# A change to a kernel

A Trainium2 kernel in raw Bass. Each change is traced through the code before it is run; then its result is given, and at the end why.

## The inputs

The reference program's inputs, by name, type and shape:

~~~text
x: float32 [3125, 256]
src: int32 [53125]
dst: int32 [53125]
edge_weight: float32 [53125]
L1_gnn_W_heads: float32 [8, 64, 256]
L1_gnn_b_heads: float32 [8, 64]
L1_gnn_a_heads: float32 [8, 128]
L1_gnn_g_heads: float32 [8, 64]
L1_gnn_beta_heads: float32 [8, 64]
L1_gnn_W_out: float32 [256, 512]
L1_gnn_b_out: float32 [256]
L1_gnn_a_out: float32 [512]
L1_gnn_g_out: float32 [256]
L1_gnn_beta_out: float32 [256]
~~~

## The kernel

This version passes the check below. Parts that the changes do not touch are left out, as marked.

~~~python
import concourse.bass as bass
from concourse import mybir
from contextlib import ExitStack
F32 = mybir.dt.float32
I32 = mybir.dt.int32
BF16 = mybir.dt.bfloat16
FP16 = mybir.dt.float16
U16 = mybir.dt.uint16
ALU = mybir.AluOpType
ACT = mybir.ActivationFunctionType
AX = mybir.AxisListType
P = 128
N = 3125
C = 256
HALF = C // 2
E = 53125
HEADS, D = 8, 64
HD = HEADS * D
T = -(-N // P)
LAST = N - (T - 1) * P
COLS = 420
FULL = E // COLS
TAIL = E - FULL * COLS
GP = 2
GROUPS = (E + T * (GP * P - 1)) // (GP * P)
CHUNKS = GROUPS * GP
QUAD = 4
QUADS = CHUNKS // QUAD
UNROLL = 4
SLOTS = UNROLL * QUAD
TILE_AT = 4
ROUNDS = CHUNKS // SLOTS
W1 = HD + HEADS
W2 = C + 1
BATCH = 10
BATCHES = COLS // BATCH
CUT = (0, 14 * SLOTS, CHUNKS)
WIDEST = max(CUT[1], CHUNKS - CUT[1])
SPREAD = 52
RING = 2
FIELDS = 6 * P
SLOT_W = BATCH * (FIELDS + WIDEST) // 2
BLOCK = 5
EPS = 1e-5
ALPHA = 0.2
assert CHUNKS % SLOTS == 0 and CHUNKS <= 512 and P * COLS >= E and FULL < P and COLS % BATCH == 0
assert SLOT_W <= 12 * HD and T % BLOCK == 0 and all(c % 2 == 0 for c in CUT)
def build(nc, x, src, dst, edge_weight, W_heads, b_heads, a_heads, g_heads, beta_heads,
          W_out, b_out, a_out, g_out, beta_out, out):
    ctx = ExitStack()
    with ctx:
        def sb(name, shape, dt=F32):
            return ctx.enter_context(nc.sbuf_tensor(name, shape, dt))
        def sem(name):
            return ctx.enter_context(nc.semaphore(name))
        ctx.enter_context(nc.allow_non_contiguous_dma(reason="small weight vectors"))
        bank = [ctx.enter_context(nc.psum_tensor(f"bank{i}", [P, 512], F32)) for i in range(8)]
        table_a = nc.dram_tensor("table_a", (T * P, HALF), F32, kind="Internal").ap()
        table_b = nc.dram_tensor("table_b", (T * P, HALF), F32, kind="Internal").ap()
        table_1 = nc.dram_tensor("table_1", (T * P, W1), F32, kind="Internal").ap()
        table_2 = nc.dram_tensor("table_2", (T * P, W2), F32, kind="Internal").ap()
# ... lines 62 to 67 left out
        before = sb("before", [P, P])
        ones = sb("ones", [P, COLS])
        eps = sb("eps", [P, 1])
        scratch = sb("scratch", [P, 12 * HD])
        def carve(at, a, b):
            return scratch[:, at:at + a * b].rearrange("p (a b) -> p a b", a=a)
        in_tile = scratch[:, 0:T * COLS // 2].bitcast(BF16).rearrange("p (t c) -> p t c", t=T)
# ... lines 75 to 79 left out
        ohT = carve(8 * HD, 2, QUAD * P)
        featT = carve(10 * HD, 2, HD)
        off_by = carve(10 * HD, 2 * QUAD, P)
        scratch2 = sb("scratch2", [P, 7 * COLS])
        def row_of(n, width=COLS):
            return scratch2[:, n * COLS:n * COLS + width]
        lo_i, tile_f, pos, pos_i = row_of(0).bitcast(I32), row_of(1), row_of(2), row_of(3).bitcast(I32)
        rank = row_of(4, 2 * COLS).rearrange("p (a c) -> p a c", a=2)
        mask_now = row_of(6).bitcast(BF16).rearrange("p (a c) -> p a c", a=2)
        s_odd, s_node = row_of(4, WIDEST), row_of(5, WIDEST)
        iota_i = row_of(2, 512).bitcast(I32)
        stage = row_of(0, 2 * W1).rearrange("p (a c) -> p a c", a=2)
        at = 2 * W1
        head_mean = scratch2[:, at:at + T * HEADS].rearrange("p (t h) -> p t h", h=HEADS)
        head_var = scratch2[:, at + T * HEADS:at + 2 * T * HEADS].rearrange("p (t h) -> p t h", h=HEADS)
        xs = sb("xs", [P, T, C])
        work = sb("work", [P, T, HD])
        stats = sb("stats", [P, T, 6])
        mv = sb("mv", [P, T, 2])
# ... lines 99 to 101 left out
        acc = {"S": work[:, :, C:C + HALF + 1], "D": work[:, :, 0:HALF + 1]}
# ... lines 103 to 107 left out
        def pairs(row, dt):
            return given[:, row, :].bitcast(dt).rearrange("p (c two) -> p c two", two=2)
# ... lines 110 to 124 left out
        sort_ring = sb("sort_ring", [P, BATCH * FIELDS // 2])
        def ring_field(slot, f, dt=BF16):
            a = (scratch if slot == 0 else sort_ring)[:, f * BATCH * P // 2:(f + 1) * BATCH * P // 2]
            return a.bitcast(dt).rearrange("p (j c) -> p j c", c=P)
        oh_lane = [ring_field(r, 0) for r in range(RING)]
        oh_w = [[ring_field(r, 1 + f) for f in range(3)] for r in range(RING)]
        oh_i2 = [ring_field(r, 4) for r in range(RING)]
        oh_i1 = [ring_field(r, 5, FP16) for r in range(RING)]
        s_lo = {o: sb(f"s_lo_{o}", [P, CHUNKS]) for o in "SD"}
        s_idx = {o: sb(f"s_idx_{o}", [P, CHUNKS], I32) for o in "SD"}
        s_w = {o: sb(f"s_w_{o}", [P, CHUNKS]) for o in "SD"}
        rdeg = sb("rdeg", [P, T, 1])
        rows_near = sb("rows_near", [P, SLOTS // 2, W1])
        rows_far = given[:, :, :].rearrange("p a c -> p (a c)")[:, 0:SLOTS // 2 * W1].rearrange("p (a c) -> p a c", c=W1)
        rows0 = rows_near[:, :, :].rearrange("p a c -> p (a c)")[:, 0:SLOTS * (HALF + 1)].rearrange("p (a c) -> p a c", c=HALF + 1)
        chunk_rows = rows_near[:, :, :].rearrange("p a c -> p (a c)")[:, SLOTS * (HALF + 1):SLOTS * (HALF + 1) + BATCH * WIDEST // 2]
        oh_chunk = [a.bitcast(BF16).rearrange("p (j c) -> p j c", c=WIDEST) for a in (scratch[:, BATCH * FIELDS // 2:SLOT_W], chunk_rows)]
        def row_slots(a, n):
            return (rows_near if a < SLOTS // 2 else rows_far)[:, a % (SLOTS // 2):a % (SLOTS // 2) + n, :]
        oh = sb("oh", [P, SLOTS, P])
        oh_flat = oh[:, :, :].rearrange("p a c -> p (a c)")
        wh = oh_flat[:, 0:4 * C].rearrange("p (k c) -> p k c", c=C)
        wo = oh_flat[:, 4 * C:4 * C + 2 * HD].rearrange("p (k c) -> p k c", c=HD)
        score = sb("score", [P, 2, QUAD * HEADS])
        lrelu = sb("lrelu", [P, 2, QUAD * HEADS])
# ... lines 150 to 171 left out
        rows_scaled = sem("rows_scaled")
# ... lines 173 to 190 left out
        edges_sorted = sem("edges_sorted")
        stats_ready = sem("stats_ready")
        moments_ready = sem("moments_ready")
        std_ready = sem("std_ready")
        nb_ready = sem("nb_ready")
        normed = sem("normed")
        tab_ab = sem("tab_ab")
        tab_1 = [sem(f"tab_1{i}") for i in range(2)]
        tab_2 = [sem(f"tab_2{i}") for i in range(2)]
        gathered = [sem(f"gathered{i}") for i in range(SLOTS)]
        chunks_summed = sem("chunks_summed")
        oh_ready = {o: sem(f"oh_ready_{o}") for o in "SD12"}
        sum_ready = {o: sem(f"sum_ready_{o}") for o in "12"}
        sum_free = {o: sem(f"sum_free_{o}") for o in "SD12"}
        ohT_psum = {o: sem(f"ohT_psum_{o}") for o in "12"}
        ohT_ready = {o: sem(f"ohT_ready_{o}") for o in "12"}
        ssrc_ready = {o: sem(f"ssrc_ready_{o}") for o in "12"}
        off_made = {o: sem(f"off_made_{o}") for o in "12"}
        z_ready = {o: sem(f"z_ready_{o}") for o in "12"}
# ... lines 210 to 228 left out
        def batch_after(step):
            return (step + 1) * BATCHES // SPREAD - 1 if step < SPREAD and (step + 1) * BATCHES // SPREAD > step * BATCHES // SPREAD else None
        def part_beside(phase, step):
            if phase == 0 and step >= CUT[1] // QUAD:
                return 2, "D", 0, batch_after(step - CUT[1] // QUAD)
            return (1, "S", 1, batch_after(step)) if phase == 0 else (3, "D", 1, batch_after(step))
        def tile_numbers(engine, o, at, n):
            return nc.values_load_multi_w_load_instructions(
                group_tile[o][0:1, bass.ds(at, n)], engines=[engine], min_val=0, max_val=T - 1,
                skip_runtime_bounds_check_because="clamped to T - 1 when made")[1]
        block = ctx.enter_context(nc.Block())
        @block.sync
        def _(sp):
            sp.wait_ge(q_pad, 3)
            for k, d, a in (("src", src, nat["src"]), ("dst", dst, nat["dst"]), ("w", edge_weight, nat_w)):
                sp.dma_start(a[0:FULL, :], d[0:FULL * COLS].rearrange("(p c) -> p c", c=COLS)).then_inc(q_edges[k], 16)
                sp.dma_start(a[FULL:FULL + 1, 0:TAIL], d[FULL * COLS:E][None, :]).then_inc(q_edges[k], 16)
            sp.wait_ge(pad_row, 1)
            sp.dma_start(xs[:, 0:T - 1, :], x[0:(T - 1) * P, :].rearrange("(t p) c -> p t c", p=P)).then_inc(q_x, 16)
# ... lines 248 to 259 left out
            for table, half in ((table_a, 0), (table_b, 1)):
                sp.dma_start(table.rearrange("(t p) c -> p t c", p=P),
                             work[:, :, half * HALF:(half + 1) * HALF]).then_inc(tab_ab, 16)
            sp.wait_ge(edges_sorted, 4)
            sp.dma_start(bias["1"], b_heads.rearrange("h d -> (h d)").partition_broadcast(P)).then_inc(q_gains, 16)
# ... lines 265 to 269 left out
            for o, table, width, landed in (("1", table_1, W1, tab_1), ("2", table_2, W2, tab_2)):
                for t in range(T):
                    sp.wait_ge(dense_dve[o], t + 1)
                    sp.dma_start(table[t * P:(t + 1) * P, :], stage[:, t % 2, 0:width]).then_inc(landed[t % 2], 16)
            for t in range(T):
                n = P if t < T - 1 else LAST
                sp.wait_ge(final_ready, t + 1)
                sp.dma_start(out[t * P:t * P + n, :], final[0:n, t % 4, :]).then_inc(q_out[t % 4], 16)
            for k in range(4):
                sp.wait_ge(q_out[k], 16 * ((T + 3 - k) // 4))
        @block.gpsimd
        def _(pool):
            nc.gpsimd.iota(iota_i[:, :], pattern=[[1, 512]], base=0, channel_multiplier=0).then_inc(iota_made, 1)
            nc.gpsimd.iota(row_i[:, :], pattern=[[0, 1]], base=0, channel_multiplier=1).then_inc(iota_made, 1)
            nc.gpsimd.memset(xs[:, T - 1, :], 0.0).then_inc(pad_row, 1)
            nc.gpsimd.memset(work[:, :, C:HD], 0.0).then_inc(acc_zeroed, 1)
            def gather(table, to, order, c):
                nc.gpsimd.indirect_dma_start(
                    out=to, out_offset=None, in_=table[:, :],
                    in_offset=bass.IndirectOffsetOnAxis(ap=s_idx[order][:, c:c + 1], axis=0),
                ).then_inc(gathered[c % SLOTS], 16)
            def gather_layer0(phase, order, table):
                for c in range(CHUNKS):
                    if c in CUT:
                        pool.wait_ge(edges_sorted, phase * 2 + CUT.index(c) + 1)
                    pool.wait_ge(chunks_summed, phase * CHUNKS + c + 1)
                    gather(table, rows0[:, c % SLOTS, 0:HALF], order, c)
            def gather_layer1(o, table, width):
                for c in range(CHUNKS):
                    if c >= SLOTS and o == "1":
                        pool.wait_ge(msg_ready[o], c + 1 - SLOTS)
                    elif c >= SLOTS:
                        pool.wait_ge(sum_ready[o], (c - SLOTS) // GP + 1)
                    gather(table, row_slots(c % SLOTS, 1)[:, 0, 0:width], "S", c)
            linked = [0]
            def link(ins):
                linked[0] += 1
                ins.then_inc(pool_chain, 1)
                pool.wait_ge(pool_chain, linked[0])
            g = nc.gpsimd
            def both(a):
                return a.unsqueeze(2).to_broadcast([P, COLS, 2])
            def weight_parts():
                a, b = given[:, 10, :], given[:, 11, :]
                link(g.tensor_copy(w_part[0], both(nat_w[:, :])))
                link(g.tensor_copy(a, w_part[0][:, :, 0]))
                link(g.tensor_tensor(a, nat_w[:, :], a, ALU.subtract))
                link(g.tensor_copy(w_part[1], both(a)))
                link(g.tensor_copy(b, w_part[1][:, :, 0]))
                link(g.tensor_tensor(b, a, b, ALU.subtract))
                link(g.tensor_copy(w_part[2], both(b)))
            def index_fields(o, n):
                pool.wait_ge(bits_made, n)
                g.tensor_copy(half_index[o], both(bits[0]))
                link(g.tensor_tensor(bits[1], bits[1], bits[2], ALU.add))
                g.tensor_scalar(odd_and_lo[o], bits[1], 1.0, None, ALU.add).then_inc(fields_made, 1)
            pool.wait_ge(q_edges["w"], 32)
            weight_parts()
            index_fields("S", 1)
            index_fields("D", 2)
            pool.wait_ge(tab_ab, 32)
            nc.gpsimd.memset(acc["D"], 0.0).then_inc(acc_zeroed, 1)
            gather_layer0(0, "S", table_a)
            gather_layer0(1, "D", table_b)
            def clear(o, t, width):
                pool.wait_ge(featT_psum[o], t + 1)
                nc.gpsimd.memset(work[:, t, 0:width], 0.0).then_inc(acc_cleared, 1)
            for t in range(T):
                clear("1", t, HD)
            pool.wait_ge(tab_1[0], 16 * ((T + 1) // 2))
            pool.wait_ge(tab_1[1], 16 * (T // 2))
            gather_layer1("1", table_1, W1)
            pool.wait_ge(q_gains, 16 * 6)
            for t in range(T):
                pool.wait_ge(head_sum, t + 1)
                y = work[:, t, :].rearrange("p (h d) -> p h d", h=HEADS)
                nc.gpsimd.tensor_tensor(y, y, head_mean[:, t, :].unsqueeze(2).to_broadcast([P, HEADS, D]), ALU.subtract).then_inc(centred, 1)
            LAG = 4
            for t in range(T + LAG):
                if t < T:
                    pool.wait_ge(scaled, t + 1)
                    nc.gpsimd.tensor_tensor(work[:, t, :], work[:, t, :], gh[:, :], ALU.mult).then_inc(gained, 1)
                if t >= LAG:
                    clear("2", t - LAG, C)
            pool.wait_ge(tab_2[0], 16 * ((T + 1) // 2))
            pool.wait_ge(tab_2[1], 16 * (T // 2))
            gather_layer1("2", table_2, W2)
            for t in range(T):
                pool.wait_ge(scaled, T + t + 1)
                nc.gpsimd.tensor_tensor(work[:, t, 0:C], work[:, t, 0:C], betao[:, :], ALU.add).then_inc(offset_added, 1)
        @block.scalar
        def _(act):
            def place_fields(part, o, b):
                n = part * BATCHES + b
                act.wait_ge(lane_ready, n + 1)
                for j in range(BATCH):
                    c = b * BATCH + j
                    last = nc.scalar.activation(oh_i2[n % RING][:, j, :], oh_lane[n % RING][:, j, :], ACT.Copy,
                                                scale=odd_and_lo[o][:, c:c + 1])
                last.then_inc(fields_ready, 1)
            def scale_rows(o, phase, q):
                for k in range(QUAD):
                    c, slot = q * QUAD + k, (q * QUAD + k) % SLOTS
                    act.wait_ge(gathered[slot], 16 * (phase * ROUNDS + c // SLOTS + 1))
                    nc.scalar.activation(rows0[:, slot, 0:HALF], rows0[:, slot, 0:HALF], ACT.Copy,
                                         scale=s_w[o][:, c:c + 1]).then_inc(rows_scaled, 1)
            def normalise(t):
                nc.scalar.activation(norm[:, bass.ds(t, 1), :].rearrange("p t c -> p (t c)"), xs[:, bass.ds(t, 1), :].rearrange("p t c -> p (t c)"),
                                     ACT.Relu, bias=nbias[:, bass.ds(t, 1)], scale=rstd[:, bass.ds(t, 1)]).then_inc(normed, 1)
            act.wait_ge(pe_chain, 1)
            for m in range(2):
                nc.scalar.copy(whT[:, m, :], bank[m][:, :])
                nc.scalar.copy(woT[:, 2 * m:2 * m + 2, 0:C], bank[2 + m][:, :].rearrange("p (k c) -> p k c", k=2))
            nc.scalar.copy(ahT[:, :, :].rearrange("p k c -> p (k c)"), bank[4][:, 0:32])
            nc.scalar.copy(woT[:, :, C:C + 2], bank[4][:, 32:40].rearrange("p (k c) -> p k c", c=2))
            nc.scalar.copy(bah[0:1, :], bank[5][0:1, 0:16])
            nc.scalar.copy(bao[0:1, :], bank[5][0:1, 16:18]).then_inc(w_evac, 1)
            act.wait_ge(fields_made, 1)
            for b in range(BATCHES):
                if b == 15:
                    act.wait_ge(moments_ready, T)
                    nc.scalar.activation(rstd[:, :], mv[:, :, 1], ACT.Sqrt, bias=eps[:, :]).then_inc(std_ready, 1)
                    act.wait_ge(nb_ready, 1)
                for t in range(2 * (b - 16), min(T, 2 * (b - 15))) if b >= 16 else ():
                    normalise(t)
                place_fields(0, "S", b)
            for o, phase in (("S", 0), ("D", 1)):
                act.wait_ge(fields_made, 2)
                for q in range(QUADS):
                    scale_rows(o, phase, q)
# ... lines 400 to 402 left out
            def evacuate_features(o, t, nk):
                act.wait_ge(featT_psum[o], t + 1)
                if t >= 2:
                    act.wait_ge(dense_psum[o], t - 1)
                nc.scalar.copy(featT[:, t % 2, 0:nk], bank[t % 2][:, 0:nk]).then_inc(featT_ready[o], 1)
            for b in range(1, T // BLOCK + 2):
                if b <= T // BLOCK:
                    act.wait_ge(moments_ready, T + b * BLOCK)
                    nc.scalar.activation(rstd[:, (b - 1) * BLOCK:b * BLOCK], mv[:, (b - 1) * BLOCK:b * BLOCK, 1], ACT.Sqrt,
                                         bias=eps[:, :]).then_inc(std_ready, 1)
                    act.wait_ge(nb_ready, 1 + b)
                for t in range((b - 1) * BLOCK, b * BLOCK):
                    if b <= T // BLOCK:
# ... lines 416 to 418 left out
            def attend(o):
                heads = HEADS if o == "1" else 1
                def one_hots(q, u):
                    side = u % 2 * QUAD
                    if not isinstance(q, int) or q >= 2:
                        act.wait_ge(oh_ready[o], q - 1)
                    for k in range(QUAD):
                        last = nc.scalar.activation(off_by[:, side + k, :], iota_f[:, 0:P], ACT.Abs, scale=-1.0,
                                                    bias=s_lo["S"][:, bass.ds(q * QUAD + k, 1)])
                    last.then_inc(off_made[o], 1)
                    act.wait_ge(off_made[o], q + 1)
                    nc.scalar.activation(oh[:, u % UNROLL * QUAD:(u % UNROLL + 1) * QUAD, :], off_by[:, side:side + QUAD, :], ACT.Relu,
                                         scale=-1.0, bias=ones[:, 0:1]).then_inc(oh_ready[o], 1)
                def transposed(q, u):
                    act.wait_ge(ohT_psum[o], q + 1)
                    nc.scalar.activation(ohT[:, u % 2, :], bank[u % 2][:, :], ACT.Copy).then_inc(ohT_ready[o], 1)
                def weights(q, u):
                    act.wait_ge(lrelu_ready[o], q + 1)
                    nc.scalar.activation(e_att[:, u % 2, 0:QUAD * heads], lrelu[:, u % 2, 0:QUAD * heads], ACT.Exp,
                                         scale=-1.0).then_inc(e_ready[o], 1)
                def turn(i):
                    for u in range(UNROLL):
                        q = i * UNROLL + u
                        if not isinstance(i, int) or q + 1 < QUADS:
                            weights(i * UNROLL + (u + 1), u + 1)
                        if not isinstance(i, int) or q + 2 < QUADS:
                            transposed(i * UNROLL + (u + 2), u)
                        if not isinstance(i, int) or q + 3 < QUADS:
                            if not isinstance(i, int) or q >= 1:
                                act.wait_ge(sum_ready[o], i * (2 * UNROLL) + 2 * u)
                            one_hots(i * UNROLL + (u + 3), u + 3)
# ... lines 450 to 459 left out
            def elu_exponential(n, slot, y):
                e = neg_exp[:, slot, 0:y.shape[-1]]
                act.wait_ge(offset_added, n + 1)
                if n >= 2:
                    act.wait_ge(z_done, n - 1)
                nc.scalar.activation(e, y, ACT.Relu, scale=-1.0).then_inc(act_chain, 1)
                act.wait_ge(act_chain, n + 1)
                nc.scalar.activation(e, e, ACT.Exp, scale=-1.0).then_inc(exp_ready, 1)
# ... lines 468 to 484 left out
            for t in range(T + 2):
                if t < T:
                    act.wait_ge(gained, T + t + 1)
                    nc.scalar.activation(work[:, t, 0:C], work[:, t, 0:C], ACT.Copy, scale=rstd[:, t:t + 1]).then_inc(scaled, 1)
                if t >= 2:
                    elu_exponential(T + t - 2, (T + t) % 2, work[:, t - 2, 0:C])
        @block.tensor
        def _(pe):
            def prefix(n):
                pe.wait_ge(counted, T * (n + 1))
                nc.tensor.matmul(bank[6][:, 0:T], before[:, :], count[:, :], start=True, stop=True)
                nc.tensor.matmul(bank[7][:, 0:T], ones[:, 0:P], count[:, :], start=True, stop=True).then_inc(offsets, 1)
                pe.wait_ge(tiles_found, n + 1)
                for j in range(2):
                    last = nc.tensor.matmul(bank[7][0:1, (2 + j) * P:(3 + j) * P], tile_of[:, j:j + 1], ident[:, :],
                                            start=True, stop=True)
                last.then_inc(tiles_in_row, 1)
            pe.wait_ge(consts_made, 1)
            prefix(0)
            pe.wait_ge(q_weights, 16 * 9)
            for k in range(4):
                for m in range(2):
# ... lines 507 to 526 left out
            def place(part, h, b):
                n, at, to = part * BATCHES + b, CUT[h], CUT[h + 1]
                if b == 0 and part >= 2:
                    pe.wait_ge(edges_sorted, part - 1)
                pe.wait_ge(col_ready, n + 1)
                pe.wait_ge(fields_ready, n + 1)
                for j in range(BATCH):
                    start, stop = b == 0 and j == 0, b == BATCHES - 1 and j == BATCH - 1
                    chunks = oh_chunk[n % RING][:, j, 0:to - at]
                    for f in range(3):
                        nc.tensor.matmul(bank[0][:, at:to], oh_w[n % RING][f][:, j, :], chunks, start=start and f == 0, stop=stop and f == 2)
                    nc.tensor.matmul(bank[1][:, at:to], oh_i1[n % RING][:, j, :], chunks, start=start, stop=stop)
                    last = nc.tensor.matmul(bank[2][:, at:to], oh_i2[n % RING][:, j, :], chunks, start=start, stop=stop)
                last.then_inc(col_free, 1)
            def sum_rows(o, phase, q):
                pe.wait_ge(oh_ready[o], q + 1)
                for k in range(QUAD):
                    c = q * QUAD + k
                    g, slot = c // GP, c % SLOTS
                    if k % GP == 0:
                        pe.wait_ge(sum_free[o], g + 1)
                    pe.wait_ge(rows_scaled, phase * CHUNKS + c + 1)
                    nc.tensor.matmul(bank[4 + g % 4][:, 0:HALF + 1], oh[:, slot, :], rows0[:, slot, :],
                                     start=(k % GP == 0), stop=(k % GP == GP - 1)).then_inc(chunks_summed, 1)
            pe.wait_ge(w_evac, 1)
            for b in range(BATCHES):
                place(0, 0, b)
                if b == 14:
                    prefix(1)
            for o, phase in (("S", 0), ("D", 1)):
                for q in range(QUADS):
                    sum_rows(o, phase, q)
                    part, po, h, b = part_beside(phase, q)
                    if b is not None:
                        place(part, h, b)
            def dense(o, nk, width, rhs, rhs_s, b_s, ns, feats_ready, feat):
                for t in range(T + 1):
                    if t < T:
                        feats_ready(t)
                        if t >= 2:
                            pe.wait_ge(featT_ready[o], t - 1)
                        for k in range(nk):
                            last = nc.tensor.transpose(bank[t % 2][:, k * P:(k + 1) * P], feat[:, t, k * P:(k + 1) * P], ident[:, :])
                        last.then_inc(featT_psum[o], 1)
                    if t >= 1:
                        u = t - 1
                        pe.wait_ge(featT_ready[o], u + 1)
                        if u >= 2:
                            pe.wait_ge(dense_dve[o], u - 1)
                        for k in range(nk):
                            last = nc.tensor.matmul(bank[2 + u % 2][:, 0:width], featT[:, u % 2, k * P:(k + 1) * P], rhs[:, k, :],
# ... lines 578 to 586 left out
            def attend(o):
                heads, width, s_src = (HEADS, HD, s_src1) if o == "1" else (1, C, s_src2)
                def transposed(q, u):
                    pe.wait_ge(oh_ready[o], q + 1)
                    for k in range(QUAD):
                        last = nc.tensor.transpose(bank[u % 2][:, k * P:(k + 1) * P], oh[:, u % UNROLL * QUAD + k, :], ident[:, :])
                    last.then_inc(ohT_psum[o], 1)
                def source_scores(q, u, tiles):
                    pe.wait_ge(ohT_ready[o], q + 1)
                    for k in range(QUAD):
                        last = nc.tensor.matmul(bank[2 + u % 2][:, k * heads:(k + 1) * heads], ohT[:, u % 2, k * P:(k + 1) * P],
                                                s_src[:, bass.ds(tiles[k // 2], 1), :].rearrange("p t h -> p (t h)"),
                                                start=True, stop=True)
                    last.then_inc(ssrc_ready[o], 1)
                def sums(q, u):
                    for k in range(QUAD):
                        if k % GP == 0:
                            pe.wait_ge(sum_free[o], q * 2 + (k // GP + 1))
                        pe.wait_ge(msg_ready[o], q * QUAD + (k + 1))
                        m = msg[:, u % 2 * QUAD + k, 0:width]
                        if o == "1":
# ... lines 608 to 614 left out
                def turn(i):
                    n = 2 * UNROLL if not isinstance(i, int) or i < ROUNDS - 1 else 2 * UNROLL - 2
                    tiles = tile_numbers(mybir.EngineType.PE, "S", i * (2 * UNROLL) + (TILE_AT + 2), n)
                    for u in range(UNROLL):
                        q = i * UNROLL + u
                        if not isinstance(i, int) or q + 1 < QUADS:
                            source_scores(i * UNROLL + (u + 1), u + 1, tiles[2 * u:2 * u + 2])
                        if not isinstance(i, int) or q + 2 < QUADS:
                            transposed(i * UNROLL + (u + 2), u + 2)
                        sums(q, u)
                transposed(0, 0)
                transposed(1, 1)
                source_scores(0, 0, tile_numbers(mybir.EngineType.PE, "S", TILE_AT, 2))
# ... lines 628 to 630 left out
                turn(ROUNDS - 1)
            dense("1", 2, HD, whT, ahT, bah, 2 * HEADS, lambda t: pe.wait_ge(normed, T + t + 1), norm)
            pe.wait_ge(dense_dve["1"], T)
            attend("1")
            dense("2", 4, C + 2, woT, None, bao, 2, lambda t: pe.wait_ge(z_done, t + 1), work)
            pe.wait_ge(dense_dve["2"], T)
            attend("2")
        @block.vector
        def _(dve):
            v = nc.vector
            linked = [0]
            def link(ins):
                linked[0] += 1
                ins.then_inc(dve_chain, 1)
                dve.wait_ge(dve_chain, linked[0])
# ... lines 646 to 657 left out
            link(v.tensor_scalar(pad_at[:, :], row_f[:, :], float(-FULL), 0.0, ALU.add, ALU.max))
            link(v.tensor_scalar(pad_at[:, :], pad_at[:, :], float(COLS), float(P * CHUNKS + 1), ALU.mult, ALU.add))
            v.tensor_copy(group_no[:, 0:1], row_f[:, :])
            v.tensor_scalar(group_no[:, 1:2], row_f[:, :], float(P), None, ALU.add)
            v.tensor_copy(iota_lane[:, :], iota_i[:, 0:P])
            v.tensor_copy(iota_chunk[:, :], iota_i[:, 0:CHUNKS])
            v.tensor_scalar(ident[:, :], iota_f[:, 0:P], row_f[:, :], None, ALU.is_equal)
            link(v.tensor_scalar(before[:, :], iota_f[:, 0:P], row_f[:, :], None, ALU.is_gt))
            dve.sem_inc(consts_made, 1)
            dve.sem_inc(chunks_summed, SLOTS)
            dve.sem_inc(col_free, RING)
            for o in "SD":
                dve.sem_inc(sum_free[o], 4)
            def tile_statistics(t):
                v.bn_stats(stats[:, bass.ds(t, 1), :].rearrange("p t c -> p (t c)"),
                           xs[:, bass.ds(t, 1), :].rearrange("p t c -> p (t c)")).then_inc(stats_ready, 1)
            def tile_moments(t, before):
                dve.wait_ge(stats_ready, t + (before + 1))
                v.bn_aggr(mv[:, t, :], stats[:, t, :]).then_inc(moments_ready, 1)
            def scales(n, a, b):
                dve.wait_ge(std_ready, n + 1)
                link(v.reciprocal(rstd[:, a:b], rstd[:, a:b]))
                v.scalar_tensor_tensor(out=nbias[:, a:b], in0=mv[:, a:b, 0], scalar=-1.0, in1=rstd[:, a:b],
                                       op0=ALU.mult, op1=ALU.mult).then_inc(nb_ready, 1)
            def at_t(a, t):
                return a[:, bass.ds(t, 1), :].rearrange("p t c -> p (t c)")
            def split_key(key):
                link(v.tensor_scalar(lo_i[:, :], key, 7, None, ALU.logical_shift_right))
                link(v.tensor_copy(tile_f[:, :], lo_i[:, :]))
            def index_bits(key, other):
                v.tensor_scalar(bits[0], other, 1, None, ALU.logical_shift_right)
                v.tensor_scalar(bits[1], other, 1, 7, ALU.bitwise_and, ALU.logical_shift_left)
                v.tensor_scalar(bits[2], key, P - 1, None, ALU.bitwise_and).then_inc(bits_made, 1)
            def count_tile(t, mask):
                v.tensor_scalar(mask, tile_f[:, :], float(t), 0.0, ALU.is_equal, ALU.add,
                                accum_out=count[:, t:t + 1]).then_inc(counted, 1)
            def rank_tile(t, mask, before, between=None):
                side = t % 2
                v.tensor_tensor_scan(rank[:, side, :], ones[:, :], mask, first[:, t:t + 1], ALU.mult, ALU.add).then_inc(ranked, 1)
                if between:
                    between()
                dve.wait_ge(ranked, before + t + 1)
                return v.copy_predicated(pos[:, :], mask.bitcast(U16), rank[:, side, :])
            def mask_tile(t):
                v.tensor_scalar(mask_now[:, t % 2, :], tile_f[:, :], float(t), None, ALU.is_equal).then_inc(masked, 1)
            def rank_tile_again(t, before):
                dve.wait_ge(masked, t + 1)
                return rank_tile(t, mask_now[:, t % 2, :], before, (lambda: mask_tile(t + 1)) if t + 1 < T else None)
# ... lines 706 to 721 left out
            def chunks_and_lanes(o, n, last):
                if last is not None:
                    link(last)
                link(v.tensor_scalar(pos[:, :], pos[:, :], -1.0, None, ALU.add))
                link(v.tensor_copy(pos_i[:, :], pos[:, :]))
                link(v.tensor_scalar(lo_i[:, :], pos_i[:, :], P - 1, None, ALU.bitwise_and))
                link(v.tensor_copy(lane[o], lo_i[:, :].unsqueeze(2).to_broadcast([P, COLS, 2])))
                link(v.tensor_scalar(lo_i[:, :], pos_i[:, :], 7, None, ALU.logical_shift_right))
                link(v.tensor_copy(chunk[o], lo_i[:, :].unsqueeze(2).to_broadcast([P, COLS, 2])))
                dve.wait_ge(tiles_in_row, n + 1)
                v.tensor_copy(group_tile[o][0:1, TILE_AT:], bank[7][0:1, 2 * P:2 * P + GROUPS])
            def place_batch(part, o, h, b):
                n, width = part * BATCHES + b, CUT[h + 1] - CUT[h]
                slot, cols = n % RING, slice(b * BATCH, (b + 1) * BATCH)
                def two(a):
                    return a.rearrange("p j (c two) -> p j c two", two=2)
                def along(a, w):
                    return a[:, cols, :].unsqueeze(2).to_broadcast([P, BATCH, w // 2, 2])
                def across(a, w):
                    return a.rearrange("p (c two) -> p c two", two=2).unsqueeze(1).to_broadcast([P, BATCH, w // 2, 2])
                dve.wait_ge(col_free, n + 1)
                v.tensor_tensor(two(oh_lane[slot]), across(iota_lane[:, :], P), along(lane[o], P), ALU.is_equal).then_inc(lane_ready, 1)
                v.tensor_tensor(two(oh_chunk[slot][:, :, 0:width]), across(iota_chunk[:, CUT[h]:CUT[h + 1]], width),
                                along(chunk[o], width), ALU.is_equal)
                dve.wait_ge(lane_ready, n + 1)
                for f in range(3):
                    v.tensor_tensor(two(oh_w[slot][f]), two(oh_lane[slot]), along(w_part[f], P), ALU.mult)
                v.tensor_tensor(two(oh_i1[slot]), two(oh_lane[slot]), along(half_index[o], P), ALU.mult).then_inc(col_ready, 1)
            def merge(part, o, h):
                at, to = CUT[h], CUT[h + 1]
                odd, node = s_odd[:, 0:to - at], s_node[:, 0:to - at]
                dve.wait_ge(col_free, RING + (part + 1) * BATCHES)
                link(v.tensor_scalar(node, bank[2][:, at:to], -1.0, None, ALU.add))
                link(v.tensor_scalar(odd, node, float(P), None, ALU.is_ge))
                v.scalar_tensor_tensor(out=s_idx[o][:, at:to], in0=bank[1][:, at:to], scalar=2.0, in1=odd, op0=ALU.mult, op1=ALU.add)
                v.tensor_copy(s_w[o][:, at:to], bank[0][:, at:to])
                link(v.scalar_tensor_tensor(out=s_lo[o][:, at:to], in0=odd, scalar=-float(P), in1=node, op0=ALU.mult, op1=ALU.add))
                dve.sem_inc(edges_sorted, 1)
            def one_hots(o, phase, q):
                dve.wait_ge(chunks_summed, phase * CHUNKS + q * QUAD + QUAD)
                v.tensor_tensor(oh[:, q * QUAD % SLOTS:q * QUAD % SLOTS + QUAD, :],
                                iota_f[:, 0:P].unsqueeze(1).to_broadcast([P, QUAD, P]),
                                s_lo[o][:, q * QUAD:(q + 1) * QUAD].unsqueeze(2).to_broadcast([P, QUAD, P]),
                                ALU.is_equal).then_inc(oh_ready[o], 1)
            def add_group(o, acc, tile, g, psum, banks):
                dve.wait_ge(sum_free[o], g + banks)
                a = acc[:, bass.ds(tile, 1), :].rearrange("p t c -> p (t c)")
                v.tensor_add(a, a, psum).then_inc(sum_free[o], 1)
            def add_sums(o, phase, q, tiles):
                for j in range(2):
                    g = q * 2 + j
                    dve.wait_ge(chunks_summed, SLOTS + phase * CHUNKS + GP * (g + 1))
                    add_group(o, acc[o], tiles[j], g, bank[4 + g % 4][:, 0:HALF + 1], 4)
            def layer0(o, phase, between):
                for q in range(QUADS):
                    if q % 4 == 0:
                        tiles = tile_numbers(mybir.EngineType.DVE, o, TILE_AT + 2 * q - 4, 8)
                    one_hots(o, phase, q)
                    if q >= 2:
                        add_sums(o, phase, q - 2, tiles[q % 4 * 2:q % 4 * 2 + 2])
                    part, po, h, b = part_beside(phase, q)
                    if b is not None:
                        place_batch(part, po, h, b)
                        if b == BATCHES - 1:
                            merge(part, po, h)
                    between(q)
                tiles = tile_numbers(mybir.EngineType.DVE, o, TILE_AT + GROUPS - 4, 4)
                for j in range(2):
                    add_sums(o, phase, QUADS - 2 + j, tiles[2 * j:2 * j + 2])
                dve.wait_ge(sum_free[o], GROUPS + 4)
            def degrees(o):
                link(v.tensor_scalar(rdeg[:, :, :], acc[o][:, :, HALF:HALF + 1], 1.0, None, ALU.max))
                link(v.reciprocal(rdeg[:, :, :], rdeg[:, :, :]))
            def add_means(o, half, a, b):
                mean = acc[o][:, a:b, 0:HALF]
                link(v.tensor_tensor(mean, mean, rdeg[:, a:b, :].to_broadcast([P, b - a, HALF]), ALU.mult))
                link(v.tensor_tensor(half[:, a:b, :], half[:, a:b, :], mean, ALU.add))
            dve.wait_ge(q_edges["src"], 32)
            split_key(nat["src"])
# ... lines 801 to 822 left out
                    first_positions(1)
                    mask_tile(0)
                if 17 <= b < 17 + T:
                    last = rank_tile_again(b - 17, T)
                if b == 16 + T:
                    link(last)
                place_batch(0, "S", 0, b)
            merge(0, "S", 0)
            chunks_and_lanes("D", 1, None)
            dve.wait_ge(acc_zeroed, 1)
            dve.wait_ge(pe_chain, 1)
            dve.wait_ge(fields_made, 2)
            layer0("S", 0, lambda q: None)
            dve.wait_ge(acc_zeroed, 2)
            def means_between(q):
                if q == 56:
                    degrees("S")
                if q >= 60 and q % 4 == 0 and (q - 60) // 4 < T // BLOCK:
                    t = (q - 60) // 4 * BLOCK
                    add_means("S", xs[:, :, 0:HALF], t, t + BLOCK)
            layer0("D", 1, means_between)
            degrees("D")
            def dense(o, width, ns, s_src, landed, t):
                dve.wait_ge(dense_psum[o], t + 1)
                if t >= 2:
                    dve.wait_ge(landed[t % 2], 16 * (t // 2))
                v.tensor_tensor(stage[:, t % 2, 0:width], bank[2 + t % 2][:, 0:width], bias[o], ALU.add)
                s = bank[4 + t % 2][:, 0:2 * ns] if o == "1" else bank[2 + t % 2][:, width:width + 2]
                v.tensor_copy(s_src[:, t, :], s[:, 0:ns])
                v.tensor_copy(stage[:, t % 2, width:width + ns], s[:, ns:2 * ns]).then_inc(dense_dve[o], 1)
            dve.wait_ge(q_gains, 16 * 6)
            for b in range(T // BLOCK + 2):
# ... lines 855 to 866 left out
            def attend(o):
                heads, width = (HEADS, HD) if o == "1" else (1, C)
                acc = work[:, :, 0:width]
                dve.sem_inc(sum_free[o], 4)
                def scores(i, q, u):
                    n = QUAD * heads
                    dve.wait_ge(ssrc_ready[o], q + 1)
                    for k in range(QUAD):
                        b = u % UNROLL * QUAD + k
                        dve.wait_ge(gathered[b], i * 16 + 16 * ((1 + int(o)) * ROUNDS + 1 + u // UNROLL))
                    v.tensor_tensor(score[:, u % 2, 0:n].rearrange("p (k h) -> p k h", h=heads),
                                    bank[2 + u % 2][:, 0:n].rearrange("p (k h) -> p k h", h=heads),
                                    row_slots(u % UNROLL * QUAD, QUAD)[:, :, width:width + heads], ALU.add).then_inc(z_ready[o], 1)
                    dve.wait_ge(z_ready[o], q + 1)
                    v.scalar_tensor_tensor(out=lrelu[:, u % 2, 0:n], in0=score[:, u % 2, 0:n], scalar=ALPHA,
                                           in1=score[:, u % 2, 0:n], op0=ALU.mult, op1=ALU.max).then_inc(lrelu_ready[o], 1)
                def messages(q, u):
                    dve.wait_ge(e_ready[o], q + 1)
                    for k in range(QUAD):
                        row = row_slots(u * QUAD + k, 1)[:, 0, 0:width]
                        e, m = e_att[:, u % 2, k * heads:(k + 1) * heads], msg[:, u % 2 * QUAD + k, 0:width]
                        if heads == 1:
                            ins = v.tensor_scalar(m[:, 0:P], oh[:, u * QUAD + k, :], e, None, ALU.mult)
                        else:
                            ins = v.tensor_tensor(m.rearrange("p (h d) -> p h d", h=heads),
                                                  row.rearrange("p (h d) -> p h d", h=heads),
                                                  e.unsqueeze(2).to_broadcast([P, heads, D]), ALU.mult)
                        ins.then_inc(msg_ready[o], 1)
                def add_groups(q, u, tiles):
                    for j in range(2):
                        dve.wait_ge(sum_ready[o], q * 2 + (j + 1))
                        add_group(o, acc, tiles[j], q * 2 + j, bank[4 + u % 2 * 2 + j][:, 0:width], 4)
                def turn(i):
                    tiles = tile_numbers(mybir.EngineType.DVE, "S", i * (2 * UNROLL) + (TILE_AT - 2), 2 * UNROLL)
                    for u in range(UNROLL):
                        q, static = i * UNROLL + u, isinstance(i, int)
                        messages(q, u)
                        if not static or q + 1 < QUADS:
                            scores(i, i * UNROLL + (u + 1), u + 1)
                        if not static or q >= 1:
                            add_groups(i * UNROLL + (u - 1), u - 1, tiles[2 * u:2 * u + 2])
# ... lines 908 to 912 left out
                add_groups(QUADS - 1, UNROLL - 1, tile_numbers(mybir.EngineType.DVE, "S", TILE_AT + GROUPS - 2, 2))
            dve.wait_ge(acc_cleared, T)
            attend("1")
            dve.wait_ge(sum_free["1"], GROUPS + 4)
            def per_head(a):
                return a.rearrange("p (h d) -> p h d", h=HEADS)
            LAG = 3
# ... lines 920 to 928 left out
            link(v.reciprocal(head_var[:, :, :], head_var[:, :, :]))
            def elu(n, slot, y):
                dve.wait_ge(exp_ready, n + 1)
                return v.scalar_tensor_tensor(out=y, in0=neg_exp[:, slot, 0:y.shape[-1]], scalar=-1.0, in1=y, op0=ALU.add, op1=ALU.max)
# ... lines 933 to 946 left out
            def finish(t):
                y = work[:, t, 0:C]
                elu(T + t, (T + t) % 2, y).then_inc(z_done, 1)
                dve.wait_ge(z_done, T + t + 1)
                if t >= 4:
                    dve.wait_ge(q_out[t % 4], 16 * (t // 4))
                v.tensor_tensor(final[:, t % 4, :], y, xs[:, t, :], ALU.add).then_inc(final_ready, 1)
# ... lines 954 to 968 left out
_INS = ["x", "src", "dst", "edge_weight", "L1_gnn_W_heads", "L1_gnn_b_heads", "L1_gnn_a_heads", "L1_gnn_g_heads",
        "L1_gnn_beta_heads", "L1_gnn_W_out", "L1_gnn_b_out", "L1_gnn_a_out", "L1_gnn_g_out", "L1_gnn_beta_out"]
def kernel(**inputs):
# ... lines 972 to 977 left out
    for name in _INS:
        a = _np.ascontiguousarray(inputs[name])
        arrays[f"in_{name}"] = a
        args.append(nc.dram_tensor(f"in_{name}", a.shape, _mybir.dt.from_np(a.dtype), kind="ExternalInput").ap())
    args.append(nc.dram_tensor("out_x", (N, C), _mybir.dt.float32, kind="ExternalOutput").ap())
# ... lines 983 to 985 left out
~~~

## The check

Each version is built for the chip and then run in the instruction-level simulator with its race detector on. The run must end, and the outputs must be finite and agree with the reference within bounds. A version can fail by a data race, a semaphore race, a deadlock, NaN or inf, wrong values, a read of memory that it has not written, or a refusal by the build. The simulator fills memory that was never written with NaN and refuses most reads of bytes that still belong to an earlier tile. The race detector takes semaphore waits and drains, with what follows from them, as order. Queue order serves between TensorE's matmuls and transposes, except in the row-tile case below; on another engine it does not order a compute instruction's write after an earlier compute instruction's read, whatever the distance. It also counts as data races, when nothing orders them, two engines on one PSUM bank and 32-partition quadrant, reads included; two matmuls from different row tiles of one tiling mode into one bank and quadrant; and two Pool instructions in which different Q7 cores both read or both write the same 16 partitions, the cores being counted from each operand's start partition. A wait on an engine's compute instruction covers its earlier compute instructions. Most reads of SBUF or PSUM bytes last written under another tensor's name are refused, padding included.

## Change 1, to the kernel above

~~~diff
--- before.py
+++ after.py
@@ -38,6 +38,8 @@
 WIDEST = max(CUT[1], CHUNKS - CUT[1])
 SPREAD = 52
 RING = 2
+ROWS0 = 2 * SLOTS
+SUMS0 = 10
 FIELDS = 6 * P
 SLOT_W = BATCH * (FIELDS + WIDEST) // 2
 BLOCK = 5
@@ -86,7 +88,7 @@
         lo_i, tile_f, pos, pos_i = row_of(0).bitcast(I32), row_of(1), row_of(2), row_of(3).bitcast(I32)
         rank = row_of(4, 2 * COLS).rearrange("p (a c) -> p a c", a=2)
         mask_now = row_of(6).bitcast(BF16).rearrange("p (a c) -> p a c", a=2)
-        s_odd, s_node = row_of(4, WIDEST), row_of(5, WIDEST)
+        s_odd, s_node = scratch2[:, 5 * COLS:5 * COLS + WIDEST], scratch2[:, 6 * COLS:6 * COLS + WIDEST]
         iota_i = row_of(2, 512).bitcast(I32)
         stage = row_of(0, 2 * W1).rearrange("p (a c) -> p a c", a=2)
         at = 2 * W1
@@ -137,6 +139,12 @@
         rows_near = sb("rows_near", [P, SLOTS // 2, W1])
         rows_far = given[:, :, :].rearrange("p a c -> p (a c)")[:, 0:SLOTS // 2 * W1].rearrange("p (a c) -> p a c", c=W1)
         rows0 = rows_near[:, :, :].rearrange("p a c -> p (a c)")[:, 0:SLOTS * (HALF + 1)].rearrange("p (a c) -> p a c", c=HALF + 1)
+        more_rows0 = scratch2[:, 0:SLOTS * (HALF + 1)].rearrange("p (a c) -> p a c", c=HALF + 1)
+        def row0(n):
+            return (rows0 if n % ROWS0 < SLOTS else more_rows0)[:, n % SLOTS, :]
+        def sum0(g):
+            at = g % 2 * (HALF + 1)
+            return bank[3 + g % SUMS0 // 2][:, at:at + HALF + 1]
         chunk_rows = rows_near[:, :, :].rearrange("p a c -> p (a c)")[:, SLOTS * (HALF + 1):SLOTS * (HALF + 1) + BATCH * WIDEST // 2]
         oh_chunk = [a.bitcast(BF16).rearrange("p (j c) -> p j c", c=WIDEST) for a in (scratch[:, BATCH * FIELDS // 2:SLOT_W], chunk_rows)]
         def row_slots(a, n):
@@ -197,7 +205,8 @@
         tab_ab = sem("tab_ab")
         tab_1 = [sem(f"tab_1{i}") for i in range(2)]
         tab_2 = [sem(f"tab_2{i}") for i in range(2)]
-        gathered = [sem(f"gathered{i}") for i in range(SLOTS)]
+        gathered = [sem(f"gathered{i}") for i in range(ROWS0)]
+        rows_made = sem("rows_made")
         chunks_summed = sem("chunks_summed")
         oh_ready = {o: sem(f"oh_ready_{o}") for o in "SD12"}
         sum_ready = {o: sem(f"sum_ready_{o}") for o in "12"}
@@ -283,24 +292,27 @@
             nc.gpsimd.iota(row_i[:, :], pattern=[[0, 1]], base=0, channel_multiplier=1).then_inc(iota_made, 1)
             nc.gpsimd.memset(xs[:, T - 1, :], 0.0).then_inc(pad_row, 1)
             nc.gpsimd.memset(work[:, :, C:HD], 0.0).then_inc(acc_zeroed, 1)
-            def gather(table, to, order, c):
+            def gather(table, to, order, c, landed):
                 nc.gpsimd.indirect_dma_start(
                     out=to, out_offset=None, in_=table[:, :],
                     in_offset=bass.IndirectOffsetOnAxis(ap=s_idx[order][:, c:c + 1], axis=0),
-                ).then_inc(gathered[c % SLOTS], 16)
+                ).then_inc(landed, 16)
             def gather_layer0(phase, order, table):
                 for c in range(CHUNKS):
                     if c in CUT:
                         pool.wait_ge(edges_sorted, phase * 2 + CUT.index(c) + 1)
-                    pool.wait_ge(chunks_summed, phase * CHUNKS + c + 1)
-                    gather(table, rows0[:, c % SLOTS, 0:HALF], order, c)
+                    n = phase * CHUNKS + c
+                    if n == SLOTS:
+                        pool.wait_ge(rows_made, 1)
+                    pool.wait_ge(chunks_summed, n + 1)
+                    gather(table, row0(n)[:, 0:HALF], order, c, gathered[n % ROWS0])
             def gather_layer1(o, table, width):
                 for c in range(CHUNKS):
                     if c >= SLOTS and o == "1":
                         pool.wait_ge(msg_ready[o], c + 1 - SLOTS)
                     elif c >= SLOTS:
                         pool.wait_ge(sum_ready[o], (c - SLOTS) // GP + 1)
-                    gather(table, row_slots(c % SLOTS, 1)[:, 0, 0:width], "S", c)
+                    gather(table, row_slots(c % SLOTS, 1)[:, 0, 0:width], "S", c, gathered[c % SLOTS])
             linked = [0]
             def link(ins):
                 linked[0] += 1
@@ -369,9 +381,10 @@
                 last.then_inc(fields_ready, 1)
             def scale_rows(o, phase, q):
                 for k in range(QUAD):
-                    c, slot = q * QUAD + k, (q * QUAD + k) % SLOTS
-                    act.wait_ge(gathered[slot], 16 * (phase * ROUNDS + c // SLOTS + 1))
-                    nc.scalar.activation(rows0[:, slot, 0:HALF], rows0[:, slot, 0:HALF], ACT.Copy,
+                    c = q * QUAD + k
+                    n = phase * CHUNKS + c
+                    act.wait_ge(gathered[n % ROWS0], 16 * (n // ROWS0 + 1))
+                    nc.scalar.activation(row0(n)[:, 0:HALF], row0(n)[:, 0:HALF], ACT.Copy,
                                          scale=s_w[o][:, c:c + 1]).then_inc(rows_scaled, 1)
             def normalise(t):
                 nc.scalar.activation(norm[:, bass.ds(t, 1), :].rearrange("p t c -> p (t c)"), xs[:, bass.ds(t, 1), :].rearrange("p t c -> p (t c)"),
@@ -543,10 +556,10 @@
                 for k in range(QUAD):
                     c = q * QUAD + k
                     g, slot = c // GP, c % SLOTS
-                    if k % GP == 0:
-                        pe.wait_ge(sum_free[o], g + 1)
+                    if k == 0:
+                        pe.wait_ge(sum_free[o], g + QUAD // GP)
                     pe.wait_ge(rows_scaled, phase * CHUNKS + c + 1)
-                    nc.tensor.matmul(bank[4 + g % 4][:, 0:HALF + 1], oh[:, slot, :], rows0[:, slot, :],
+                    nc.tensor.matmul(sum0(g), oh[:, slot, :], row0(phase * CHUNKS + c),
                                      start=(k % GP == 0), stop=(k % GP == GP - 1)).then_inc(chunks_summed, 1)
             pe.wait_ge(w_evac, 1)
             for b in range(BATCHES):
@@ -664,10 +677,10 @@
             v.tensor_scalar(ident[:, :], iota_f[:, 0:P], row_f[:, :], None, ALU.is_equal)
             link(v.tensor_scalar(before[:, :], iota_f[:, 0:P], row_f[:, :], None, ALU.is_gt))
             dve.sem_inc(consts_made, 1)
-            dve.sem_inc(chunks_summed, SLOTS)
+            dve.sem_inc(chunks_summed, ROWS0)
             dve.sem_inc(col_free, RING)
             for o in "SD":
-                dve.sem_inc(sum_free[o], 4)
+                dve.sem_inc(sum_free[o], SUMS0)
             def tile_statistics(t):
                 v.bn_stats(stats[:, bass.ds(t, 1), :].rearrange("p t c -> p (t c)"),
                            xs[:, bass.ds(t, 1), :].rearrange("p t c -> p (t c)")).then_inc(stats_ready, 1)
@@ -758,7 +771,8 @@
                 link(v.scalar_tensor_tensor(out=s_lo[o][:, at:to], in0=odd, scalar=-float(P), in1=node, op0=ALU.mult, op1=ALU.add))
                 dve.sem_inc(edges_sorted, 1)
             def one_hots(o, phase, q):
-                dve.wait_ge(chunks_summed, phase * CHUNKS + q * QUAD + QUAD)
+                if phase or q >= SLOTS // QUAD:
+                    dve.wait_ge(chunks_summed, ROWS0 - SLOTS + phase * CHUNKS + q * QUAD + QUAD)
                 v.tensor_tensor(oh[:, q * QUAD % SLOTS:q * QUAD % SLOTS + QUAD, :],
                                 iota_f[:, 0:P].unsqueeze(1).to_broadcast([P, QUAD, P]),
                                 s_lo[o][:, q * QUAD:(q + 1) * QUAD].unsqueeze(2).to_broadcast([P, QUAD, P]),
@@ -770,25 +784,25 @@
             def add_sums(o, phase, q, tiles):
                 for j in range(2):
                     g = q * 2 + j
-                    dve.wait_ge(chunks_summed, SLOTS + phase * CHUNKS + GP * (g + 1))
-                    add_group(o, acc[o], tiles[j], g, bank[4 + g % 4][:, 0:HALF + 1], 4)
+                    dve.wait_ge(chunks_summed, ROWS0 + phase * CHUNKS + QUAD * (q + 1))
+                    add_group(o, acc[o], tiles[j], g, sum0(g), SUMS0)
             def layer0(o, phase, between):
                 for q in range(QUADS):
-                    if q % 4 == 0:
-                        tiles = tile_numbers(mybir.EngineType.DVE, o, TILE_AT + 2 * q - 4, 8)
                     one_hots(o, phase, q)
-                    if q >= 2:
-                        add_sums(o, phase, q - 2, tiles[q % 4 * 2:q % 4 * 2 + 2])
+                    if q >= 4:
+                        if q % 4 == 0:
+                            tiles = tile_numbers(mybir.EngineType.DVE, o, TILE_AT + 2 * q - 8, 8)
+                        add_sums(o, phase, q - 4, tiles[q % 4 * 2:q % 4 * 2 + 2])
                     part, po, h, b = part_beside(phase, q)
                     if b is not None:
                         place_batch(part, po, h, b)
                         if b == BATCHES - 1:
                             merge(part, po, h)
                     between(q)
-                tiles = tile_numbers(mybir.EngineType.DVE, o, TILE_AT + GROUPS - 4, 4)
-                for j in range(2):
-                    add_sums(o, phase, QUADS - 2 + j, tiles[2 * j:2 * j + 2])
-                dve.wait_ge(sum_free[o], GROUPS + 4)
+                tiles = tile_numbers(mybir.EngineType.DVE, o, TILE_AT + GROUPS - 8, 8)
+                for j in range(4):
+                    add_sums(o, phase, QUADS - 4 + j, tiles[2 * j:2 * j + 2])
+                dve.wait_ge(sum_free[o], GROUPS + SUMS0)
             def degrees(o):
                 link(v.tensor_scalar(rdeg[:, :, :], acc[o][:, :, HALF:HALF + 1], 1.0, None, ALU.max))
                 link(v.reciprocal(rdeg[:, :, :], rdeg[:, :, :]))
@@ -829,6 +843,7 @@
                 place_batch(0, "S", 0, b)
             merge(0, "S", 0)
             chunks_and_lanes("D", 1, None)
+            v.memset(more_rows0[:, :, HALF:HALF + 1], 1.0).then_inc(rows_made, 1)
             dve.wait_ge(acc_zeroed, 1)
             dve.wait_ge(pe_chain, 1)
             dve.wait_ge(fields_made, 2)
@@ -873,7 +888,7 @@
                     dve.wait_ge(ssrc_ready[o], q + 1)
                     for k in range(QUAD):
                         b = u % UNROLL * QUAD + k
-                        dve.wait_ge(gathered[b], i * 16 + 16 * ((1 + int(o)) * ROUNDS + 1 + u // UNROLL))
+                        dve.wait_ge(gathered[b], i * 16 + 16 * (int(o) * ROUNDS + 1 + u // UNROLL))
                     v.tensor_tensor(score[:, u % 2, 0:n].rearrange("p (k h) -> p k h", h=heads),
                                     bank[2 + u % 2][:, 0:n].rearrange("p (k h) -> p k h", h=heads),
                                     row_slots(u % UNROLL * QUAD, QUAD)[:, :, width:width + heads], ALU.add).then_inc(z_ready[o], 1)
~~~

### Trace

1. Hunks in order.
 - Constants `ROWS0 = 32` and `SUMS0 = 10`.
 - `s_odd` and `s_node` move from rows 4 and 5 of `scratch2` to rows 5 and 6.
 - `more_rows0` takes 16 slots of 129 floats at `scratch2[:, 0:2064]`; `row0(n)` picks one of 32 row slots; `sum0(g)` picks banks 3..7, two groups a bank.
 - `gathered` grows from 16 to 32; `rows_made` is new.
 - The Pool gathers, the ScalarE `scale_rows`, and the TensorE `sum_rows` use the new slots and counts.
 - VectorE: initial increments, `one_hots`, `add_sums`, the lag in `layer0` (2 quads to 4), a `memset` of ones, and the layer-1 count in `scores`.

2. Constants. GROUPS = (53125 + 25·255)//256 = 232, so CHUNKS = 464, QUADS = 116, ROUNDS = 29, HALF = 128, WIDEST = 240, CUT = (0, 224, 464), BATCHES = 42. Both phases have 928 chunks, which is 29·32.

3. Row slot reuse. `chunks_summed` starts at 32. The gather of n waits for n+1. At n = 31 the value 32 already serves. At n = 32 it needs 33, so chunk 0, which used the same slot, has been summed. At n = 927 it needs 928, so chunk 895 is done. ScalarE waits `gathered[n % ROWS0] >= 16 * (n // ROWS0 + 1)`: n = 16 is slot 16 at 16; n = 464 is slot 16 (464 = 14·32 + 16) at 240, the fifteenth use. Numbering by n rather than c keeps the half round at the phase change consistent. Two gathers on one semaphore are never both in flight, because the later one waits for the sum of the earlier. This closes.

4. Does layer 1 count from the right base? Each of the 32 semaphores receives 29 completions in layer 0. Layer "1" waits for 16·(29+1+i) on slots 0..15, and layer "2" for 16·(58+1+i). `int(o) * ROUNDS` gives exactly 29 and 58. The old base counted 58 per slot over 16 slots, so the subtraction of one ROUNDS is right.

5. Memory under `more_rows0`. It ends at 2064, below row 5 at 2100, so `s_odd` (2100..2339) and `s_node` (2520..2759) miss it. Its bytes hold `lo_i`, `tile_f`, `pos`, `pos_i` and part of `rank`. Can a gather land while these are still in use? The first gather into it is n = 16, behind `pool.wait_ge(rows_made, 1)`. That increment is on the memset after `chunks_and_lanes("D", 1, None)`, whose last use of these rows is `link(v.tensor_copy(chunk[o], lo_i...))`. The link waits for completion, so the memset itself is also ordered after those reads. No printed layer-0 line uses rows 0..4 otherwise. Lines 99-124 are partly left out, so no claim is made for names defined there.

6. Does moving `s_odd` and `s_node` damage the D sort still pending at `merge(0, "S", 0)`? That merge precedes `chunks_and_lanes("D", ...)`, which needs `pos` in row 2. The merge now writes rows 5 and 6, the second half of `rank` and `mask_now`. The last ranking is b = 41, and `if b == 16 + T: link(last)` waits for its `copy_predicated`, covering the earlier reads. `pos` is untouched. Later merges reuse the rows behind the final link of the preceding merge.

7. The ones column. The memset writes column 128 of 16 slots; gathers and scaling write 0:128 only. TensorE reads all 129 after `oh_ready["S"]`, incremented by a VectorE instruction later than the memset, and a wait covers earlier ones of that engine. Every byte read therefore has a writer under the same `scratch2` name.

8. PSUM slots. Groups 2q and 2q+1 share bank 3 + q % 5, at columns 0:129 and 129:258, within 512. The second group's start clears the written bits of the first; is its sum lost? With GP = 2, group 2q gets its stop matmul at k = 1 before group 2q+1 starts at k = 2. The Trainium skill's PSUM page says such a start clears bits and not data, so the finished sum stays.

9. Bank conflict between TensorE and VectorE. TensorE waits at k = 0 for `sum_free >= 2q + 2`. From 10, q = 5 needs 12: groups 0 and 1, bank 3's previous pair, are both added. At q = 115 it needs 232, so groups through 221 are added. VectorE reads after `ROWS0 + phase * CHUNKS + QUAD * (q + 1)`, when all four matmuls of that bank are complete; waiting only for the first group would leave the second being written in the bank. The bank × quadrant rule is kept in both directions.

10. Phase change and other users of banks. S quad 115 and D quad 0 both use bank 3, and `sum_free["D"]` starts afresh at 10. TensorE D also needs `oh_ready["D"]`, issued after `dve.wait_ge(sum_free[o], GROUPS + SUMS0)` for S, 242, so S is fully read. Bank 3 earlier held weight transposes, released by `w_evac`. Bank 7 holds the D tile row, read in `chunks_and_lanes` before `oh_ready["S"]`. `place` stays in banks 0..2. Layer-1 `dense` follows normalisation behind the end of D.

11. One-hot slots. These remain 16. For q = 4 in phase 0 the wait is 16 + 20 = 36, so chunks 0..3 are summed. In phase 1, q = 0 waits 16 + 464 + 4 = 484, so chunks through 451 are done, exactly the last user of slots 0..3. The skipped waits, 20, 24, 28 and 32, are met by the initial 32. The old weights under `oh` are separately behind `pe_chain`.

12. Tile numbers. At q = 4 the load starts at TILE_AT + 0 and its eight values serve groups 0..7 for q = 4..7. At q = 112 it starts at group 216 and serves quads 108..111. The tail loads groups 224..231 and uses pairs 0..3 for quads 112..115. All 232 are added once. `add_group` waits 10 + g, ordering the repeated adds into one tile.

13. Deadlock. At trip q VectorE waits at most for quad q-4 (both waits equal 4q + 20 in phase 0). TensorE at quad q needs additions through quad q-5, issued by trip q-1. The merge at step 51 needs TensorE through quad 51, whose chunks are below 224, so `edges_sorted` 2 is not needed first. The D half-0 merge ends at step 107 and D starts later. `rows_made` depends on the sort and `tiles_in_row`, while Pool supplies `fields_made` 2 and both `acc_zeroed` before gathering. No cycle forms. ScalarE lines 400-402 are left out.

14. Legality and space. Rows are fp32 and 4-byte aligned; the memset is a VectorE write to SBUF; no tensor is added. Semaphores rise by 17 against the 256 on the core, of which some are reserved; the total cannot be formed from the printed lines.

15. Layer-1 `stage` reuses rows 0..2 of `scratch2`. Its first VectorE write follows the last D sum wait, which covers TensorE, scaling and gather of those slots. No fault is found. The riskiest access is the gather into `scratch2` over the sorting rows, closed by `pool.wait_ge(rows_made, 1)` after the linked copy. The forecast is a pass, with the left-out lines as the remaining doubt.

Verdict before the run: it passes the check (chance of passing: 86 in 100).

### Result

The version passed the check. It also gave the right result on a Trainium2 chip.

## Why change 1 passed

A near version failed with a data race:

~~~text
PsumBankConflict: PSUM bank conflict (core 0): DVE READ(bank6) and the earlier PE WRITE(bank6) both use PSUM bank 6, partitions 0-31, and nothing orders them: the earlier instruction is PE instruction #2314 and engine DVE is only synchronized with PE instructions through #2312.
Prior Instruction I-17445 :  PE Matmult wait:S[rows_scaled]>=18 out=[dt.float32@bank6_set+258:[[512, 128], [1, 129]]] in=[dt.float32@scratch2_set+129:[[2940, 128], [1, 129]], dt.float32@oh_set+128:[[2048, 128], [1, 128]]] start_tensor_calc=False stop_tensor_calc=True tile_size=(128, 128) tile_position=(0, 0)  update:S[chunks_summed]++1
[cut]
~~~

From that version to this one:

~~~diff
--- before.py
+++ after.py
@@ -40,5 +40,5 @@
 RING = 2
 ROWS0 = 2 * SLOTS
-SUMS0 = 12
+SUMS0 = 10
 FIELDS = 6 * P
 SLOT_W = BATCH * (FIELDS + WIDEST) // 2
@@ -144,6 +144,6 @@
             return (rows0 if n % ROWS0 < SLOTS else more_rows0)[:, n % SLOTS, :]
         def sum0(g):
-            at = g % SUMS0 % 3 * (HALF + 1)
-            return bank[4 + g % SUMS0 // 3][:, at:at + HALF + 1]
+            at = g % 2 * (HALF + 1)
+            return bank[3 + g % SUMS0 // 2][:, at:at + HALF + 1]
         chunk_rows = rows_near[:, :, :].rearrange("p a c -> p (a c)")[:, SLOTS * (HALF + 1):SLOTS * (HALF + 1) + BATCH * WIDEST // 2]
         oh_chunk = [a.bitcast(BF16).rearrange("p (j c) -> p j c", c=WIDEST) for a in (scratch[:, BATCH * FIELDS // 2:SLOT_W], chunk_rows)]
@@ -557,6 +557,6 @@
                     c = q * QUAD + k
                     g, slot = c // GP, c % SLOTS
-                    if k % GP == 0:
-                        pe.wait_ge(sum_free[o], g + 1)
+                    if k == 0:
+                        pe.wait_ge(sum_free[o], g + QUAD // GP)
                     pe.wait_ge(rows_scaled, phase * CHUNKS + c + 1)
                     nc.tensor.matmul(sum0(g), oh[:, slot, :], row0(phase * CHUNKS + c),
@@ -785,5 +785,5 @@
                 for j in range(2):
                     g = q * 2 + j
-                    dve.wait_ge(chunks_summed, ROWS0 + phase * CHUNKS + GP * (g + 1))
+                    dve.wait_ge(chunks_summed, ROWS0 + phase * CHUNKS + QUAD * (q + 1))
                     add_group(o, acc[o], tiles[j], g, sum0(g), SUMS0)
             def layer0(o, phase, between):
~~~

Two engines may not touch one PSUM bank and 32-partition quadrant unordered. The printed check and the Trainium skill's PSUM page both state this rule, and disjoint columns do not lift it.

The near version put three groups in a bank, so quads shared banks. Bank 6 held groups 6, 7 and 8: groups 6 and 7 belong to quad 3, group 8 to quad 4. The blamed matmul waits `rows_scaled>=18`, ends an accumulation and writes `bank6_set+258`, which fits chunk 17, the second of group 8. The DVE read is likely of group 6 or 7; the message does not say which. Their waits, `ROWS0 + phase * CHUNKS + GP * (g + 1)`, are 46 and 48, while chunk 17 needs 50. TensorE's `sum_free` wait did not hold group 8 back: it needs 9 and twelve credits were given at the start.

Here `bank[3 + g % SUMS0 // 2]` gives each quad one bank. `QUAD * (q + 1)` makes the read wait for all four of the quad's matmuls. `pe.wait_ge(sum_free[o], g + QUAD // GP)` at `k == 0` holds the bank's next quad, q + 5, until both groups are added. Two groups per bank with the old per-group waits is not run.

The trace in hindsight. The forecast was right. Step 9 decided it, and its reason is of the kind the near version's message shows: a wait for the first group alone would leave the second being written in the bank.

Step 13 is false in "At trip q VectorE waits at most for quad q-4". `place_batch` waits `col_free` at n + 1 with two starting credits. In phase 0 trip 4 places b = 3 (n = 45, wait 46), so it needs n = 43, b = 1, which TensorE queues after quad 2, that is q-2. No cycle follows, since quad 2 and that placement need from VectorE only work issued through trip 2.

The end of step 10 leans on partly left-out normalisation and dense lines. The pass settles for the simulator the doubts over left-out names in `scratch2`, ScalarE's left-out lines and the semaphore total.

To carry over. When several accumulation groups are packed into one PSUM bank, check that the reader waits for every matmul into that bank that is not itself held behind the read, not only its own group's, and that the next writer waits for every read of it.
